# A change to a kernel

A Trainium2 kernel in raw Bass. Each change is traced through the code before it is run; then its result is given, and at the end why.

## The inputs

The reference program's inputs, by name, type and shape:

~~~text
x: float32 [8, 128, 256]
ctx_2048: float32 [8, 128, 256]
mask_BxS2_bk0: bool [8, 128]
g_xattn: float32 [4]
g_ffn: float32 [4]
L0_xattn_Wq: float32 [256, 256]
L0_xattn_Wk: float32 [256, 256]
L0_xattn_Wv: float32 [256, 256]
L0_ffn_w_gate: float32 [1024, 256]
L0_ffn_w_up: float32 [1024, 256]
L0_ffn_w_down: float32 [256, 1024]
L1_xattn_ln_w: float32 [256]
L1_xattn_ln_b: float32 [256]
L1_xattn_wq: float32 [2048, 256]
L1_xattn_wq_scale: float32 []
L1_xattn_q_in_scale: float32 [256]
L1_xattn_wqx: float32 [2048, 256]
L1_xattn_wqx_scale: float32 []
L1_xattn_qx_in_scale: float32 [256]
L1_xattn_wk: float32 [1024, 256]
L1_xattn_wk_scale: float32 []
L1_xattn_k_in_scale: float32 [256]
L1_xattn_wv: float32 [1024, 256]
L1_xattn_wv_scale: float32 []
L1_xattn_v_in_scale: float32 [256]
L1_xattn_w_kv_x: float32 [2048, 256]
L1_xattn_qln_w: float32 [128]
L1_xattn_qln_b: float32 [128]
L1_xattn_kln_w: float32 [128]
L1_xattn_kln_b: float32 [128]
L1_xattn_qxln_w: float32 [128]
L1_xattn_qxln_b: float32 [128]
L1_xattn_kxln_w: float32 [128]
L1_xattn_kxln_b: float32 [128]
L1_xattn_wproj: float32 [256, 4096]
L1_xattn_proj_w_scale: float32 []
L1_xattn_proj_in_scale: float32 []
L1_xattn_proj_smooth: float32 [4096]
L1_ffn_ln1_w: float32 [256]
L1_ffn_ln2_w: float32 [256]
L1_ffn_Wq: float32 [256, 256]
L1_ffn_Wk: float32 [256, 256]
L1_ffn_Wv: float32 [256, 256]
L1_ffn_Wo: float32 [256, 256]
L1_ffn_A: float32 [256, 16]
L1_ffn_B: float32 [16, 1024]
L1_ffn_W_in_base: float32 [1024, 256]
L1_ffn_W_up_base: float32 [1024, 256]
L1_ffn_W_down: float32 [256, 1024]
L2_xattn_Wq: float32 [256, 256]
L2_xattn_bq: float32 [256]
L2_xattn_Wkv: float32 [256, 512]
L2_xattn_bkv: float32 [512]
L2_xattn_Wp: float32 [256, 256]
L2_xattn_bp: float32 [256]
L2_ffn_gate_w: float32 [256, 8]
L2_ffn_w1: float32 [8, 256, 128]
L2_ffn_b1: float32 [8, 128]
L2_ffn_w2: float32 [8, 128, 256]
L2_ffn_b2: float32 [8, 256]
L2_ffn_shared_w1: float32 [256, 256]
L2_ffn_shared_b1: float32 [256]
L2_ffn_shared_w2: float32 [256, 256]
L2_ffn_shared_b2: float32 [256]
L3_ffn_SU_ug: float32 [256]
L3_ffn_SU_dp: float32 [1024]
L3_ffn_Wscale_ug: float32 [2048]
L3_ffn_Wscale_dp: float32 [256]
L3_ffn_W_up: float32 [1024, 256]
L3_ffn_W_gate: float32 [1024, 256]
L3_ffn_W_down: float32 [256, 1024]
~~~

## The kernel

This version passes the check below. Parts that the changes do not touch are left out, as marked.

~~~python
from contextlib import ExitStack
import concourse.bass as bass
from concourse import mybir
ALU = mybir.AluOpType
ACT = mybir.ActivationFunctionType
AX = mybir.AxisListType
F32 = mybir.dt.float32
BF16 = mybir.dt.bfloat16
F16 = mybir.dt.float16
U8 = mybir.dt.uint8
U16 = mybir.dt.uint16
P = 128
NB = 8
D = 256
KC = D // P
G = 2
STEPS = NB // G
# ... lines 18 to 22 left out
    def __init__(self, sem, per=1):
        self.sem, self.per, self.base = sem, per, 0
    def at(self, i, g, k=0):
        return self.nth(i, G * k + g)
    def nth(self, i, n):
        return i * (G * self.per) + (self.base + n + 1)
class StepFlag(Flag):
    def at(self, i, k=0):
        return i * self.per + (self.base + k + 1)
class Chain:
    def __init__(self, eng, sem):
        self.eng, self.sem, self.n = eng, sem, 0
    def link(self, ins):
        ins.then_inc(self.sem, 1)
        self.n += 1
        self.eng.wait_ge(self.sem, self.n)
# ... lines 39 to 49 left out
def program(nc, t, out, layers=8):
    with ExitStack() as ctx:
# ... lines 52 to 55 left out
        def flag(name, per=1):
            return Flag(sem(name), per)
        def step_flag(name, per=1):
            return StepFlag(sem(name), per)
        def follow(earlier, per=1):
            f = Flag(earlier.sem, per)
            f.base = earlier.base + NB * earlier.per
            return f
        X = sb("X", [P, NB, D])
        xn = sb("xn", [P, G, D])
        xT = sb("xT", [P, KC, G, P])
# ... lines 67 to 69 left out
        small = sb("small", [P, G, 112])
        eps5 = sb("eps5", [P, 1])
        minus_half = sb("minus_half", [P, 96])
        ident = sb("ident", [P, P])
        ident_b = sb("ident_b", [P, P], BF16)
# ... lines 75 to 80 left out
        PS = ctx.enter_context(nc.psum_tensor("PS", [P, NB, 512], F32))
        def bank(g, n):
            return PS[:, 4 * g + n, :]
        def banks(g, n):
            return PS[:, 4 * g + n:4 * g + n + 2, :].rearrange("p a b -> p (a b)")
# ... lines 86 to 120 left out
        xT_ready = flag("xT_ready")
# ... lines 122 to 126 left out
        def norm_stats(ch, i, units=range(G)):
# ... lines 128 to 130 left out
        def norm_vector(dve, ch, i, again=None):
# ... lines 132 to 142 left out
        def norm_gpsimd(pool, ch, i, units=range(G)):
# ... lines 144 to 155 left out
        def norm_scalar(act, i):
            for g in range(G):
                act.wait_ge(xnT_done.sem, xnT_done.at(i, g))
                nc.scalar.copy(xT[:, :, g, :], bank(g, 0)[:, 0:D].rearrange("p (k t) -> p k t", k=KC)).then_inc(xT_ready.sem, 1)
# ... lines 160 to 175 left out
        def load_weights(sp, n):
            for dst, name in LOADS[n]:
                src = t[name]
                if src.shape[0] == 1:
                    src = src.broadcast_to(dst.shape)
                sp.dma_start(dst, src).then_inc(weights_in[3 if n == "3 attention" else n], 16)
        HA, DA = 32, 8
# ... lines 183 to 244 left out
        def A_tensor(pe):
# ... lines 246 to 250 left out
            def projections(i, u):
# ... lines 252 to 258 left out
                pe.wait_ge(xT_ready.sem, xT_ready.nth(i, u))
# ... lines 260 to 300 left out
                    last = nc.tensor.transpose(PS[:, 4 + half, m * P:(m + 1) * P], A_[half]["oT"][:, m, :], ident[:])
# ... lines 302 to 328 left out
        def A_scalar(act, ch):
            def feature_major(i, u):
                act.wait_ge(xnT_done.sem, xnT_done.nth(i, u))
                nc.scalar.copy(xT[:, :, u % G, :], PS[:, PREP[0], 0:D].rearrange("p (k t) -> p k t", k=KC)).then_inc(xT_ready.sem, 1)
            def squares(i, u):
# ... lines 334 to 337 left out
                nc.scalar.copy(A_[g]["v1"][:, :, 0:DA], PS[:, PREP[1], D:2 * D].rearrange("p (h d) -> p h d", h=HA)).then_inc(A_vs.sem, 1)
            def turned(i, u):
                for n, name in enumerate(("qT", "kT")):
                    act.wait_ge(A_turned.sem, A_turned.nth(i, 4 * u + 2 * n))
                    nc.scalar.copy(A_[u % G][name][:, 0:4, :].rearrange("p a b -> p (a b)"), PS[:, PREP[0], :]).then_inc(A_turned_act.sem, 1)
            def exps(i, u, half):
                r = 2 * u + half
                for j in range(4):
# ... lines 346 to 348 left out
                    nc.scalar.activation(A_[half]["p"][:, j].rearrange("p a b -> p (a b)"), PS[:, j, :], ACT.Exp,
                                         scale=DA ** -0.5).then_inc(A_exp.sem, 1)
# ... lines 351 to 373 left out
        def normed_batch(dve, i, u):
            dve.wait_ge(rstd_ready.sem, rstd_ready.nth(i, u))
            nc.vector.tensor_scalar(xn[:, u % G, :], X[:, i * G + u, :], moments[:, u % G, 0:1], rstd[:, u % G, :],
                                    ALU.subtract, ALU.mult).then_inc(xn_ready.sem, 1)
        def A_vector(dve, ch):
# ... lines 379 to 393 left out
                nc.vector.tensor_copy(A_[u % G][("qT", "kT")[n]][:, 4:8, :].rearrange("p a b -> p (a b)"),
                                      PS[:, PREP[1], :]).then_inc(A_turned_dve.sem, 1)
# ... lines 396 to 405 left out
            def out_T(i, u, half):
                dve.wait_ge(A_pv.sem, A_pv.nth(i, 2 * u + half))
                nc.vector.tensor_copy(A_[half]["oT"].rearrange("p a b -> p (a b)"), PS[:, 4 + half, :]).then_inc(A_oTs.sem, 1)
# ... lines 409 to 441 left out
        def add_to_x(dve, ch, b, res, scale):
            nc.vector.scalar_tensor_tensor(X[:, b, :], res, scale, X[:, b, :], ALU.mult, ALU.add).then_inc(x_done.sem, 1)
# ... lines 444 to 459 left out
        for g in range(G):
            w, n_ = work[:, g, :], 0
            B_[g]["q"], n_ = view(w, n_, D, dt=BF16)
            B_[g]["qT"], n_ = view(w, n_, KC, P, dt=BF16)
# ... lines 464 to 466 left out
            B_[g]["hT"], n_ = view(w, n_, FC, P)
            B_[g]["hq"], n_ = view(w, n_, FF, dt=BF16)
            B_[g]["hqT"], n_ = view(w, n_, FC, P, dt=BF16)
        B_sum = sem("B_sum_C_bound")
# ... lines 471 to 477 stand in the diff
        B_silu = flag("B_silu")
        B_h = flag("B_h")
        B_hturned = flag("B_hturned")
        B_hT = flag("B_hT")
# ... lines 482 to 486 left out
        WEIGHT_USERS.add((1, 4))
        def B_weight_sums(dve, ch):
            dve.wait_ge(weights_in[1], weights_sent[1])
            for n in range(3):
                last = nc.vector.tensor_reduce(B_wscale[:, 0, n:n + 1], wB[n].rearrange("p a b -> p (a b)"), AX.X, ALU.add,
                                               apply_absolute_value=True)
            last.then_inc(B_sum, 1)
        def B_weight_total(pe, dst):
            pe.wait_ge(B_sum, 1)
            nc.tensor.matmul(dst, ones[:], B_wscale[:, 0, 0:3], start=True, stop=True).then_inc(B_total, 1)
        def B_quantise_weights(dve, ch, total):
# ... lines 498 to 500 left out
            for n in range(3):
                w = wB[n].rearrange("p a b -> p (a b)")
                ch.link(nc.vector.tensor_scalar(w, w, B_wscale[:, 1, n:n + 1], MAGIC, ALU.mult, ALU.add))
                ch.link(nc.vector.tensor_scalar(w, w, MAGIC, 1.0, ALU.subtract, ALU.min))
# ... lines 505 to 508 left out
        B_GATE, B_UP, B_HT, B_HAD = 0, 2, 4, 6
        B_DOWN = 5
        two = lambda n: PS[:, n:n + 2, :].rearrange("p a b -> p (a b)")
        def B_tensor(pe):
# ... lines 513 to 517 left out
            def rotate_x(i, u):
                pe.wait_ge(xT_ready.sem, xT_ready.nth(i, u))
# ... lines 520 to 522 left out
            def gate_and_up(i, u):
                g = u % G
                pe.wait_ge(B_q.sem, B_q.nth(i, u))
                dst = PS[:, 0, 0:P].bitcast(BF16)
# ... lines 527 to 533 left out
                            last = nc.tensor.matmul(PS[:, at + n, :], B_[g]["qT"][:, k, :], qB[w][:, k, n * 512:(n + 1) * 512],
                                                    start=k == 0, stop=k == KC - 1)
# ... lines 536 to 540 left out
            def slot(ch, i, u, ahead):
# ... lines 542 to 558 left out
                dst = PS[:, B_HT, :].bitcast(BF16)
# ... lines 560 to 567 left out
        def B_scalar(act, ch):
            def x_T(i, u):
                act.wait_ge(xnT_done.sem, xnT_done.nth(i, u))
                nc.scalar.copy(xT[:, :, u % G, :], PS[:, 0, 0:D].rearrange("p (k t) -> p k t", k=KC)).then_inc(xT_ready.sem, 1)
            def q_T(i, u):
                g = u % G
                act.wait_ge(B_qturned.sem, B_qturned.nth(i, u))
                nc.scalar.copy(B_[g]["qT"].rearrange("p a b -> p (a b)"), PS[:, 0, 0:P].bitcast(BF16)).then_inc(B_qT.sem, 1)
            def silu(i, u):
                g = u % G
                act.wait_ge(B_gateup.sem, B_gateup.nth(i, u))
                nc.scalar.activation(B_[g]["silu"], two(B_GATE), ACT.Silu, scale=small[:, g, 4:5]).then_inc(B_silu.sem, 1)
# ... lines 580 to 583 left out
            def slot(ch, i, u, ahead):
# ... lines 585 to 590 left out
                nc.scalar.copy(B_[g]["hT"].rearrange("p a b -> p (a b)"), two(B_HT)).then_inc(B_hT.sem, 1)
# ... lines 592 to 604 left out
                nc.scalar.copy(B_[g]["hqT"].rearrange("p a b -> p (a b)"), PS[:, B_HT, :].bitcast(BF16)).then_inc(B_hqT.sem, 1)
# ... lines 606 to 610 left out
        def quantize(ch, g, src, scaled, whole, norm, done, at, scales):
# ... lines 612 to 619 left out
            nc.vector.tensor_scalar(whole, scaled, MAGIC, 127.0, ALU.subtract, ALU.min).then_inc(done, 1)
        def B_vector(dve, ch):
            def quantise_x(ch, i, u):
# ... lines 623 to 628 left out
                quantize(ch, g, PS[:, 1, 0:D], B_[g]["h"][:, 0:D], B_[g]["q"], 1.0 / 16, B_q.sem, 0, scales)
# ... lines 630 to 805 left out
        last_step = lambda i: isinstance(i, int) and i == STEPS - 1
# ... lines 807 to 822 left out
        def C_squares(act, ch, n):
# ... lines 824 to 826 left out
            for m in range(2):
                col_ = {4: 4, 5: 6}[n] + m if n >= 4 else 8 + 2 * n + m
                src = late[:, 2048 * n + 1024 * m:2048 * n + 1024 * m + 1024]
# ... lines 830 to 873 left out
        def C_high(act, ch, n):
# ... lines 875 to 883 left out
            nc.scalar.copy(parts(n)[:, 0, :], w).then_inc(C_high_done.sem, 1)
# ... lines 885 to 895 left out
        def C_proj_high(act, n):
# ... lines 897 to 900 left out
            nc.scalar.activation(proj_part(n, 0).rearrange("p a b -> p (a b)"), proj_source(n), ACT.Copy,
                                 scale=scale5[:, 0, 4:5]).then_inc(C_proj_high_done.sem, 1)
        def C_proj_low(dve, n):
            dve.wait_ge(C_proj_high_done.sem, C_proj_high_done.nth(0, n))
            nc.vector.scalar_tensor_tensor(proj_part(n, 1).rearrange("p a b -> p (a b)"), proj_source(n), scale5[:, 0, 4:5],
                                           proj_part(n, 0).rearrange("p a b -> p (a b)"), ALU.mult, ALU.subtract).then_inc(C_proj_low_done.sem, 1)
        def C_low(dve, n):
            dve.wait_ge(C_high_done.sem, C_high_done.nth(0, n))
            nc.vector.tensor_tensor(parts(n)[:, 1, :], source(n), parts(n)[:, 0, :], ALU.subtract).then_inc(C_low_done.sem, 1)
        def C_prepare(ch):
# ... lines 911 to 913 left out
            for cross, at, n in ((0, 0, 0), (1, 0, 1), (0, 4, 2)):
                sq, w_ln, scale = square[:, cross, at:at + 4], c_head[:, 4 * cross + at // 2:4 * cross + at // 2 + 1], scalar[:, n:n + 1]
# ... lines 916 to 930 left out
        def C_vector(dve, ch):
# ... lines 932 to 981 left out
            def extra(ch, i, n):
# ... lines 983 to 1013 left out
        def C_gpsimd(pool, ch):
# ... lines 1015 to 1032 left out
            def extra(ch, i, n):
# ... lines 1034 to 1042 left out
        def C_scalar(act, ch):
            def feature_major(i):
                act.wait_ge(xnT_done.sem, xnT_done.at(i, G - 1))
                for g in range(G):
                    for k in range(KC):
                        at = (g * KC + k) * P
                        last = nc.scalar.activation(xT[:, k, g, :], PS[:, VBANK, at:at + P], ACT.Identity,
                                                    scale=c_ln_w[:, k:k + 1], bias=c_ln_b[:, k:k + 1])
# ... lines 1051 to 1070 left out
            def v_out(ch, i, u):
                if brings_kv(u):
# ... lines 1073 to 1078 left out
                    nc.scalar.activation(flat(C_[g]["v"][:, (r // 2) % 2]), PS[:, VBANK, :], ACT.Copy,
                                         scale=scalar[:, 3:4] if r < 4 else 1.0).then_inc(C_v.sem, 1)
# ... lines 1081 to 1102 left out
                nc.scalar.copy(flat(C_[u % G]["pT"]), PS[:, PBANK, :]).then_inc(C_pT.sem, 1)
            def extra(ch, i, n):
# ... lines 1105 to 1108 left out
        def C_tensor(pe):
# ... lines 1110 to 1190 left out
                    last = nc.tensor.matmul(PS[:, SBANK, h * P:(h + 1) * P], c["qT"][:, h, :], c["kT"][:, 2 * (r % 2) + h // 2, :],
                                            start=True, stop=True)
# ... lines 1193 to 1223 left out
            def extra(ch, i, n):
# ... lines 1225 to 1231 left out
        DD = 16
# ... lines 1233 to 1288 left out
        TBANK_D, OBANK_D, GATE, UP, DOWN, MISC = 2, 3, 4, 5, 6, 7
# ... lines 1290 to 1296 left out
        for engine in (1, 2, 3):
# ... lines 1298 to 1311 left out
        def D_vector(dve, ch):
            def body(ch, i, s):
# ... lines 1314 to 1319 left out
                if s is not None:
# ... lines 1321 to 1326 left out
                    for g in range(G):
                        dve.wait_ge(D_rstd2.sem, D_rstd2.at(s, g))
                        nc.vector.tensor_scalar(D_xb[:, g, :], xn[:, g, :], rstd[:, g, :], None, ALU.mult).then_inc(xn_ready.sem, 1)
# ... lines 1330 to 1348 left out
                def forward(n):
                    if i is not None and n in (2, 5):
                        product(2 if n == 2 else 3)
                    if s is not None and n == 6:
                        dve.wait_ge(xT_ready.sem, xT_ready.at(s, G - 1))
# ... lines 1354 to 1379 left out
        def D_scalar(act, ch):
            def body(ch, i, s):
# ... lines 1382 to 1388 left out
                if s is not None:
                    act.wait_ge(xnT_done.sem, xnT_done.at(s, G - 1))
                    src = PS[:, MISC, :].rearrange("p (k x) -> p k x", k=KC)
# ... lines 1392 to 1394 left out
                    last.then_inc(xT_ready.sem, G)
                    act.wait_ge(D_qkv.sem, D_qkv.at(s))
                    nc.scalar.copy(D_qk.rearrange("p n t x -> p (n t x)"), PS[:, 0:4, :].rearrange("p a b -> p (a b)"))
                    nc.scalar.copy(D_v[:, :, :, 0:DD], PS[:, MISC, :].rearrange("p (g h d) -> p g h d", g=G, h=16)).then_inc(D_qkvs.sem, 1)
                if i is not None:
                    silu(1)
                def units(n):
                    if s is None:
                        return
                    if n < D_UNITS:
# ... lines 1405 to 1408 left out
                        for tt in range(4):
                            m = 4 * j + tt
                            last = nc.scalar.activation(D_p[:, n % 4, tt, :], PS[:, n % 2, tt * P:(tt + 1) * P], ACT.Exp,
                                                        scale=DD ** -0.5, bias=small[:, g, m:m + 1], accum_out=small[:, g, 16 + m:17 + m])
                        last.then_inc(D_exp.sem, 1)
                    if 0 <= n - 2 < D_UNITS:
# ... lines 1415 to 1418 left out
                        nc.scalar.copy(D_pT[:, u % 2].rearrange("p a b -> p (a b)"), PS[:, TBANK_D, :]).then_inc(D_pTs.sem, 1)
                    if n - 3 in (3, 7):
                        g = (n - 3) // 4
                        act.wait_ge(D_pv.sem, D_pv.at(s, n - 3))
                        nc.scalar.copy(D_oT[:, :, g, :], PS[:, OBANK_D, :].rearrange("p (t q) -> p t q", t=4)).then_inc(D_oTs.sem, 1)
# ... lines 1424 to 1428 left out
            nc.scalar.copy(D_turned_o.rearrange("p a b -> p (a b)"), PS[:, GATE:GATE + 2, :].rearrange("p a b -> p (a b)")).then_inc(D_folded, 1)
# ... lines 1430 to 1432 left out
        def D_tensor(pe):
            pair = lambda src, k: src[:, k].rearrange("p g t -> p (g t)")
            def body(ch, i, s):
# ... lines 1436 to 1451 left out
                def gate(c):
                    if c == 0:
                        pe.wait_ge(D_prods.sem, D_prods.at(i))
                    for f in range(2):
                        dst, at = PS[:, GATE, f * D:(f + 1) * D], (2 * c + f) * P
# ... lines 1457 to 1484 left out
                if s is not None:
                    pe.wait_ge(xT_ready.sem, xT_ready.at(s, G - 1))
# ... lines 1487 to 1554 left out
        HE, DE, TE = 16, 16, 8
        ROWS = 64
        n_ = LATE_4
        wE = {}
# ... lines 1559 to 1561 left out
        E_bias, n_ = view(late, n_, 4 * D)
        LOADS[4].append((E_bias, "E_bias"))
        LATE_5 = n_
        E_kT, _ = view(early, 0, TE, NB * P, dt=BF16)
        E_vs = sb("E_vs", [P, 2, D])
        E_v, _ = view(work[:, 0, :], 4096, NB, D)
        E_vq, _ = view(work[:, 1, :], 5120, NB, D, dt=BF16)
        E_ = [{} for _ in range(G)]
        for g in range(G):
            w, n_ = work[:, g, :], 0
            E_[g]["stack"], n_ = view(w, n_, HE, 4, DE, dt=BF16)
            E_[g]["qT"], n_ = view(w, n_, TE, P, dt=BF16)
            E_[g]["t"], n_ = view(w, n_, D)
            E_[g]["u"], n_ = view(w, n_, D)
            E_[g]["e"], n_ = view(w, n_, 1024)
            E_[g]["pb"], n_ = view(w, n_, 1024, dt=BF16)
            E_[g]["pT"], n_ = view(w, n_, NB, P, dt=BF16)
            E_[g]["oT"], n_ = view(w, n_, KC, P)
            k_, at_ = E_[g]["e"], 0
            E_[g]["kstack"], at_ = view(k_, at_, HE, 4, DE, dt=BF16)
            E_[g]["kt"], at_ = view(k_, at_, D)
            E_[g]["ku"], at_ = view(k_, at_, D)
        assert n_ <= 4096
        E_vsum, n_ = view(work[:, 1, :], 4096, D)
        ones_b, n_ = view(work[:, 1, :], n_, P, dt=BF16)
        E_kv = flag("E_kv")
        E_kvread = follow(A_sq)
        E_kt = follow(A_qkv)
        E_khi = follow(A_vs)
        E_ku = follow(A_normed)
        E_kmid = follow(A_exp)
        E_vsummed = follow(A_scores)
        E_vmax = follow(A_pv)
# ... lines 1595 to 1599 left out
        E_qread = flag("E_qread")
        E_outread = flag("E_outread")
        E_qstack = flag("E_qstack")
        E_qturned = flag("E_qturned")
        E_qTs = flag("E_qTs")
        E_scores = flag("E_scores", HE)
        E_max = flag("E_max", HE)
        E_exp = flag("E_exp", HE)
        E_pb = flag("E_pb", HE)
        E_pturned = flag("E_pturned", HE)
# ... lines 1610 to 1615 stand in the diff
        WEIGHT_USERS.add((4, 4))
        heads16 = lambda v: v.rearrange("p (h d) -> p h d", h=16)
        over_d = lambda v: v.unsqueeze(2).broadcast_to([P, HE, DE])
        def E_before_sync(sp):
            with sp.Fori(0, STEPS) as i:
                ctx_sync(sp, i)
            ctx_base[0] += STEPS
        def E_before_tensor(pe, ch):
            def project_kv(b):
# ... lines 1625 to 1628 left out
                for k in range(KC):
                    last = nc.tensor.matmul(bank(g, 0), ctxT[:, g, k, :], wE["kv"][:, k, :], start=k == 0, stop=k == KC - 1)
                last.then_inc(E_kv.sem, 1)
            def turn_kstack(b):
# ... lines 1633 to 1636 left out
                for tt in range(TE):
                    last = nc.tensor.transpose(bank(g, 2).bitcast(BF16)[:, tt * P:(tt + 1) * P],
                                               E_[g]["kstack"][:, 2 * tt:2 * tt + 2].rearrange("p a b c -> p (a b c)"), ident_b[:])
                last.then_inc(E_kturned.sem, 1)
            pe.wait_ge(x_done.sem, 4 * NB)
            for b in range(NB + G):
                if b < NB:
                    project_kv(b)
                if b >= G:
# ... lines 1646 to 1657 stand in the diff
                g = b % G
                act.wait_ge(E_kt.sem, E_kt.nth(0, b))
                if b >= G:
                    act.wait_ge(E_kturned.sem, E_kturned.nth(0, b - G))
                nc.scalar.copy(E_[g]["kstack"][:, :, 0, :], heads16(E_[g]["kt"])).then_inc(E_khi.sem, 1)
            def middle(b):
                g = b % G
                act.wait_ge(E_ku.sem, E_ku.nth(0, b))
                nc.scalar.copy(E_[g]["kstack"][:, :, 1, :], heads16(E_[g]["ku"])).then_inc(E_kmid.sem, 1)
            def k_T(b):
                g = b % G
                act.wait_ge(E_kturned.sem, E_kturned.nth(0, b))
                nc.scalar.copy(E_kT.rearrange("p t (b k) -> p t b k", b=NB)[:, :, b, :],
                               bank(g, 2).bitcast(BF16).rearrange("p (t k) -> p t k", t=TE)).then_inc(E_kTs.sem, 1)
            for b in range(NB + G):
                if b < NB:
                    high(b)
                if b >= G:
                    k_T(b - G)
                if 0 <= b - 1 < NB:
# ... lines 1678 to 1686 stand in the diff
            ch.link(nc.vector.reciprocal(r, s))
        def E_before_vector(dve, ch):
            def rounded_k(b):
                g = b % G
                e = E_[g]
# ... lines 1692 to 1694 left out
                nc.vector.tensor_tensor(E_v[:, b, :], bank(g, 0)[:, D:2 * D], E_bias[:, 2 * D:3 * D], ALU.add).then_inc(ctx_read[g], 1)
                read = nc.vector.tensor_tensor(e["kt"], bank(g, 0)[:, 0:D], E_bias[:, D:2 * D], ALU.add)
# ... lines 1697 to 1701 left out
                ch.link(nc.vector.tensor_scalar(e["kt"], e["kt"], MAGIC, MAGIC, ALU.add, ALU.subtract))
                nc.vector.tensor_tensor(heads16(e["kt"]), heads16(e["kt"]), over_d(s), ALU.mult).then_inc(E_kt.sem, 1)
            def less_high(b):
                e = E_[b % G]
# ... lines 1706 to 1708 left out
                nc.vector.tensor_tensor(heads16(e["ku"]), heads16(e["kt"]), e["kstack"][:, :, 0, :], ALU.subtract).then_inc(E_ku.sem, 1)
            def less_middle(b):
                e = E_[b % G]
                dve.wait_ge(E_kmid.sem, E_kmid.nth(0, b))
                nc.vector.tensor_tensor(e["kstack"][:, :, 2, :], heads16(e["ku"]), e["kstack"][:, :, 1, :], ALU.subtract).then_inc(E_kstack.sem, 1)
            for g in range(G):
                ch.mark(nc.vector.memset(E_[g]["kstack"][:, :, 3, :], 0.0))
                ch.mark(nc.vector.memset(E_[g]["stack"][:, :, 3, :], 0.0))
            ch.mark(nc.vector.memset(ones_b, 1.0))
            ch.restart()
            norm_stats(ch, 0)
            for b in range(NB + G):
                if b < NB:
                    rounded_k(b)
                if b == NB - 1:
                    nc.vector.tensor_reduce(E_vs[:, 1, :], E_v.rearrange("p b d -> p d b"), AX.X, ALU.max,
                                            apply_absolute_value=True).then_inc(E_vmax.sem, 1)
                if b >= G:
                    less_middle(b - G)
                if 0 <= b - 1 < NB:
                    less_high(b - 1)
                if b == 0:
# ... lines 1731 to 1737 stand in the diff
        def E_values(dve, ch):
            dve.wait_ge(E_vall, 1)
            ch.link(nc.vector.tensor_scalar(E_vs[:, 0, :], E_vs[:, 0, :], 1.0 / 127, 1e-8, ALU.mult, ALU.max))
            ch.link(nc.vector.reciprocal(E_vs[:, 1, :], E_vs[:, 0, :]))
            ch.link(nc.vector.tensor_tensor(E_v, E_v, E_vs[:, 1, :].unsqueeze(1).broadcast_to([P, NB, D]), ALU.mult))
            nc.vector.tensor_scalar(E_vq, E_v, MAGIC, MAGIC, ALU.add, ALU.subtract).then_inc(prepared, 1)
# ... lines 1744 to 1748 left out
        E_UNITS, E_DEPTH = HE * G, 8
# ... lines 1750 to 1753 left out
        def E_slots(ch, i, slots, stages):
            for n in slots:
                what, g = piece(n)
                if last_step(i) and what in (E_X, E_Q, E_STACK):
                    what = None
                for lag, stage in stages:
                    if lag is None:
                        stage(ch, i, n, what, g)
                    elif n - lag >= 0 and not (last_step(i) and n - lag >= E_UNITS):
                        stage(ch, i, n - lag)
        def E_pipeline(eng, ch, first, stages):
            first(ch)
            E_slots(ch, 0, range(0, E_DEPTH), stages)
            if ch:
                ch.restart()
            with eng.Fori(0, STEPS - 1) as i:
                E_slots(ch, i, range(E_DEPTH, E_UNITS + E_DEPTH), stages)
                if ch:
# ... lines 1772 to 1791 stand in the diff
            def scores(ch, i, u):
# ... lines 1793 to 1810 stand in the diff
                elif what == E_PROJ:
                    pe.wait_ge(E_outread.sem, E_outread.at(i, g))
                elif not last_step(i):
                    read = {E_X: xT_ready, E_Q: E_qread, E_STACK: E_qTs, None: None}[what]
# ... lines 1815 to 1889 stand in the diff
                if n == E_DEPTH and not last_step(i):
                    norm_gpsimd(pool, ch, i + 1)
            E_pipeline(pool, ch, lambda ch: None, [(None, extra)])
        def E_normed_x(dve, i):
            for g in range(G):
# ... lines 1895 to 1903 stand in the diff
            ch.link(nc.vector.tensor_scalar(e["t"], e["t"], DE ** -0.5, None, ALU.mult))
            s, r = small[:, g, 96:112], small[:, g, 16:32]
            step_of(ch, e["t"], s, r)
            ch.link(nc.vector.tensor_tensor(heads16(e["u"]), heads16(e["t"]), over_d(r), ALU.mult))
            for part in range(3):
                last = nc.vector.tensor_scalar(e["stack"][:, :, part, :], heads16(e["u"]), MAGIC, MAGIC, ALU.add, ALU.subtract)
            last.then_inc(E_qstack.sem, 1)
        def E_switch(ch, i, g):
            ch.mark(nc.vector.tensor_copy(small[:, g, 0:16], small[:, g, 96:112]))
            ch.link(nc.vector.tensor_scalar(small[:, g, 32:48], small[:, g, 96:112], -1.0, None, ALU.mult))
        def E_vector(dve, ch):
            def maximum(ch, i, u):
                h, g = head_of(u), u % G
# ... lines 1917 to 1923 stand in the diff
                h, g = head_of(u), u % G
                dve.wait_ge(E_exp.sem, E_exp.nth(i, u))
                if u >= G:
                    dve.wait_ge(E_pturned.sem, E_pturned.nth(i, u - G))
                nc.vector.tensor_scalar(E_[g]["pb"], E_[g]["e"], MAGIC, MAGIC - 1.0, ALU.add, ALU.subtract).then_inc(E_pb.sem, 1)
                if h == HE - 1:
                    ch.link(nc.vector.reciprocal(small[:, g, 16:32], small[:, g, 64:80]))
# ... lines 1931 to 1952 stand in the diff
                    return
                if n == E_DEPTH:
                    norm_stats(ch, i + 1)
                if n == E_DEPTH + 2:
# ... lines 1957 to 1963 stand in the diff
        n_ = LATE_5
        wF = {}
        for name, a, w in (("gate", KC, NE), ("w1", KC, NE * P), ("w2", NE, D), ("sw1", KC, D), ("sw2", KC, D)):
            wF[name], n_ = view(late, n_, a, w)
# ... lines 1968 to 1992 left out
        WEIGHT_USERS.add((5, 2))
        F_acc = flag("F_acc")
        def F_vector(dve, ch):
# ... lines 1996 to 2000 left out
            def route(ch, s):
# ... lines 2002 to 2013 left out
                for g in range(G):
# ... lines 2015 to 2023 left out
                    nc.vector.scalar_tensor_tensor(lo[g], one[g], sm, lo[g], ALU.mult, ALU.add).then_inc(F_gates.sem, 1)
            def body(ch, i, s):
                if s is not None:
                    norm_vector(dve, ch, s)
                if i is not None:
                    for g in range(G):
                        dve.wait_ge(F_shared.sem, F_shared.at(i, g))
                        nc.vector.tensor_copy(F_[g]["acc"], bank(g, 0)[:, 0:D]).then_inc(F_acc.sem, 1)
# ... lines 2032 to 2055 left out
        def F_scalar(act, ch):
            def body(ch, i, s):
                if i is not None:
# ... lines 2059 to 2064 left out
                    for g in range(G):
                        act.wait_ge(F_gturned.sem, F_gturned.at(i, g))
                        nc.scalar.copy(F_[g]["gT"][0:NE, :], bank(g, 1)[0:NE, 0:P]).then_inc(F_gTs.sem, 1)
                if s is not None:
                    norm_scalar(act, s)
                    for g in range(G):
                        act.wait_ge(F_diff.sem, F_diff.at(s, g))
                        nc.scalar.activation(small[:, g, 57:58], small[:, g, 56:57], ACT.Exp).then_inc(F_ratio.sem, 1)
            D_pipeline(act, ch, body)
        HIDDEN = [bank(0, 2), bank(0, 3), bank(1, 2), bank(1, 3)]
        def F_tensor(pe):
# ... lines 2076 to 2088 left out
            def shared_out(i):
                for g in range(G):
                    pe.wait_ge(F_gates.sem, F_gates.at(i, g))
                    nc.tensor.transpose(bank(g, 1)[0:NE, 0:P], small[:, g, 0:8], ident[:]).then_inc(F_gturned.sem, 1)
# ... lines 2093 to 2109 left out
            def body(ch, i, s):
# ... lines 2111 to 2121 left out
                if s is not None:
                    for g in range(G):
                        pe.wait_ge(xT_ready.sem, xT_ready.at(s, g))
# ... lines 2125 to 2163 left out
        def G_mask_rows(dve, ch):
# ... lines 2165 to 2167 left out
            nc.vector.tensor_scalar(flat(G_off), flat(G_on), 1.0, -16 * NEG, ALU.subtract, ALU.mult).then_inc(G_masked, 1)
            ch.mark(nc.vector.tensor_reduce(G_valid[:], G_on, AX.X, ALU.max))
        def G_vector(dve, ch):
# ... lines 2171 to 2173 left out
            for h in range(2):
                dve.wait_ge(rstd_ready.sem, rstd_ready.nth(0, HALF * h + HALF - 1))
                for b in range(HALF * h, HALF * h + HALF):
                    nc.vector.tensor_scalar(G_xn[:, b, :], X[:, b, :], G_moments[:, b, 0:1], G_rstd[:, b:b + 1],
                                            ALU.subtract, ALU.mult).then_inc(xn_ready.sem, 1)
# ... lines 2179 to 2197 left out
        def G_scalar(act, ch):
            for b in range(NB):
                act.wait_ge(xnT_done.sem, xnT_done.nth(0, b))
                nc.scalar.copy(G_xT[:, b, :], PS[:, b, 0:D]).then_inc(xT_ready.sem, 1)
            for b in range(NB):
# ... lines 2203 to 2205 left out
                if b:
                    act.wait_ge(G_pturned.sem, G_pturned.nth(0, b - 1))
                    nc.scalar.copy(G_pT[:, b - 1, :], PS[:, b - 1, 3 * P:4 * P]).then_inc(G_pT_done.sem, 1)
            act.wait_ge(G_pturned.sem, G_pturned.nth(0, NB - 1))
            nc.scalar.copy(G_pT[:, NB - 1, :], PS[:, NB - 1, 3 * P:4 * P]).then_inc(G_pT_done.sem, 1)
        def G_tensor(pe):
# ... lines 2212 to 2216 left out
            def scores(b):
                pe.wait_ge(xT_ready.sem, xT_ready.nth(0, b))
# ... lines 2219 to 2221 left out
            def turn_p(b):
                pe.wait_ge(G_exp.sem, G_exp.nth(0, b))
                nc.tensor.transpose(PS[:, b, 3 * P:4 * P], G_p[:, b, :], ident[:]).then_inc(G_pturned.sem, 1)
# ... lines 2225 to 2320 left out
        def H_scalar(act, ch):
            def body(ch, i, s):
                def silu(c):
                    act.wait_ge(H_gates.sem, H_gates.at(s, c))
                    for n in range(2):
                        last = nc.scalar.activation(H_silu[:, c % 2, n * D:(n + 1) * D], PS[:, H_GATE + c % 2, n * D:(n + 1) * D], ACT.Silu,
                                                    scale=H_gate[:, 2 * c + n:2 * c + n + 1])
                    last.then_inc(H_silus.sem, 1)
                if s is not None:
                    act.wait_ge(xnT_done.sem, xnT_done.at(s, G - 1))
                    for k in range(KC):
                        last = nc.scalar.activation(xT[:, k].rearrange("p g t -> p (g t)"), PS[:, H_X, k * D:(k + 1) * D], ACT.Copy,
                                                    scale=H_col[:, k:k + 1])
                    last.then_inc(xT_ready.sem, G)
                    act.wait_ge(H_rot.sem, H_rot.at(s))
                    nc.scalar.activation(H_rT.rearrange("p a b -> p (a b)"), PS[:, H_X, :], ACT.Copy, scale=1.0 / (16 * 64)).then_inc(H_rTs.sem, 1)
                    silu(0)
                    silu(1)
                if i is not None:
                    for c in range(CHUNKS):
                        act.wait_ge(H_turned.sem, H_turned.at(i, c))
                        nc.scalar.activation(H_yT[:, 2 * c:2 * c + 2].rearrange("p a b -> p (a b)"), PS[:, H_ROT + c % 2, :], ACT.Copy,
                                             scale=1.0 / (32 * 64)).then_inc(H_yTs.sem, 1)
# ... lines 2344 to 2348 left out
        def H_tensor(pe):
            def body(ch, i, s):
# ... lines 2351 to 2361 left out
                if s is not None:
# ... lines 2363 to 2368 left out
                    pe.wait_ge(xT_ready.sem, xT_ready.at(s, G - 1))
# ... lines 2370 to 2581 left out
~~~

## The check

Each version is built for the chip and then run in the instruction-level simulator with its race detector on. The run must end, and the outputs must be finite and agree with the reference within bounds. A version can fail by a data race, a semaphore race, a deadlock, NaN or inf, wrong values, a read of memory that it has not written, or a refusal by the build. The simulator fills memory that was never written with NaN and refuses most reads of bytes that still belong to an earlier tile.

## Change 1, to the kernel above

~~~diff
--- before.py
+++ after.py
@@ -471,7 +471,7 @@
         B_total = sem("B_total")
         B_quantised = sem("B_quantised")
         B_had = flag("B_had_C_vp")
-        B_q = flag("B_q")
+        B_q = flag("B_q_E_oread")
         B_qturned = flag("B_qturned")
         B_qT = flag("B_qT")
         B_gateup = flag("B_gateup")
@@ -1610,6 +1610,7 @@
         E_pT = flag("E_pT", HE)
         E_pv = flag("E_pv", HE)
         E_o = flag("E_o")
+        E_oread = follow(B_q)
         E_oturned = flag("E_oturned")
         E_oTs = flag("E_oTs")
         E_out = flag("E_out")
@@ -1646,12 +1647,12 @@
                     turn_kstack(b - G)
                 if b == 1:
                     for g in range(G):
-                        E_turn_x(pe, 0, g)
+                        E_turn_x(pe, 0, g, bank(g, 1))
                 if b == 2:
                     for g in range(G):
-                        E_project_q(pe, 0, g)
+                        E_project_q(pe, 0, g, bank(g, 1))
                 if b in (4, 5):
-                    E_turn_stack(pe, 0, b - 4)
+                    E_turn_stack(pe, 0, b - 4, bank(b - 4, 1))
             pe.wait_ge(E_kTs.sem, E_kTs.nth(0, NB - 1))
         def E_before_scalar(act, ch):
             def high(b):
@@ -1678,9 +1679,9 @@
                     middle(b - 1)
                 if b == 0:
                     for g in range(G):
-                        E_x_T(act, 0, g)
+                        E_x_T(act, 0, g, bank(g, 1))
                 if b in (4, 5):
-                    E_q_T(act, 0, b - 4)
+                    E_q_T(act, 0, b - 4, bank(b - 4, 1))
         def step_of(ch, x, s, r):
             ch.link(nc.vector.tensor_reduce(s, heads16(x), AX.X, ALU.max, apply_absolute_value=True))
             ch.link(nc.vector.tensor_scalar(s, s, 1.0 / 127, 1e-8, ALU.mult, ALU.max))
@@ -1731,7 +1732,7 @@
                     E_normed_x(dve, 0)
                 if b == 2:
                     for g in range(G):
-                        E_read_q(dve, 0, g)
+                        E_read_q(dve, 0, g, bank(g, 1))
                 if b in (3, 4):
                     E_quantised_q(dve, ch, 0, b - 3)
                     E_switch(ch, 0, b - 3)
@@ -1772,20 +1773,26 @@
                     ch.restart()
             E_slots(ch, STEPS - 1, range(E_DEPTH, E_UNITS + E_DEPTH), stages)
         head_of = lambda u: (u % E_UNITS) // G
-        def E_turn_x(pe, i, g):
+        E_S = lambda u: 2 * ((u % E_UNITS) % 3)
+        E_T, E_O = PS[:, 6, :], PS[:, 7, :]
+        scores_of = lambda u: PS[:, E_S(u):E_S(u) + 2, :].rearrange("p a b -> p (a b)")
+        def bank_used(u):
+            v = u % E_UNITS
+            return u - (3 if v >= 3 else 5 if v == 2 else 2)
+        def E_turn_x(pe, i, g, dst):
             pe.wait_ge(xn_ready.sem, xn_ready.at(i, g))
             for k in range(KC):
-                last = nc.tensor.transpose(bank(g, 1)[:, k * P:(k + 1) * P], xn[:, g, k * P:(k + 1) * P], ident[:])
+                last = nc.tensor.transpose(dst[:, k * P:(k + 1) * P], xn[:, g, k * P:(k + 1) * P], ident[:])
             last.then_inc(xnT_done.sem, 1)
-        def E_project_q(pe, i, g):
+        def E_project_q(pe, i, g, dst):
             pe.wait_ge(xT_ready.sem, xT_ready.at(i, g))
             for k in range(KC):
-                last = nc.tensor.matmul(bank(g, 1)[:, 0:D], xT[:, k, g, :], wE["q"][:, k, :], start=k == 0, stop=k == KC - 1)
+                last = nc.tensor.matmul(dst[:, 0:D], xT[:, k, g, :], wE["q"][:, k, :], start=k == 0, stop=k == KC - 1)
             last.then_inc(E_q.sem, 1)
-        def E_turn_stack(pe, i, g):
+        def E_turn_stack(pe, i, g, dst):
             pe.wait_ge(E_qstack.sem, E_qstack.at(i, g))
             for tt in range(TE):
-                last = nc.tensor.transpose(bank(g, 1).bitcast(BF16)[:, tt * P:(tt + 1) * P],
+                last = nc.tensor.transpose(dst.bitcast(BF16)[:, tt * P:(tt + 1) * P],
                                            E_[g]["stack"][:, 2 * tt:2 * tt + 2].rearrange("p a b c -> p (a b c)"), ident_b[:])
             last.then_inc(E_qturned.sem, 1)
         def E_tensor(pe):
@@ -1793,18 +1800,18 @@
                 h, g = head_of(u), u % G
                 if h == 0:
                     pe.wait_ge(E_qTs.sem, E_qTs.nth(i, g + G * (u // E_UNITS)))
-                if u >= G:
-                    pe.wait_ge(E_exp.sem, E_exp.nth(i, u - G))
+                if bank_used(u) >= 0:
+                    pe.wait_ge(E_exp.sem, E_exp.nth(i, bank_used(u)))
                 r = slice(ROWS * (h % 2), ROWS * (h % 2) + ROWS)
                 for n in range(2):
-                    last = nc.tensor.matmul(bank(g, 2 + n), E_[g]["qT"][r, h // 2, :], E_kT[r, h // 2, n * 512:(n + 1) * 512],
+                    last = nc.tensor.matmul(PS[:, E_S(u) + n, :], E_[g]["qT"][r, h // 2, :], E_kT[r, h // 2, n * 512:(n + 1) * 512],
                                             start=True, stop=True)
                 last.then_inc(E_scores.sem, 1)
             def turn(ch, i, u):
                 g = u % G
                 pe.wait_ge(E_pb.sem, E_pb.nth(i, u))
-                if u >= G:
-                    pe.wait_ge(E_pT.sem, E_pT.nth(i, u - G))
+                if u:
+                    pe.wait_ge(E_pT.sem, E_pT.nth(i, u - 1))
                 what, _ = piece(u + 2)
                 if what == E_OT:
                     pe.wait_ge(E_oTs.sem, E_oTs.at(i, g))
@@ -1815,75 +1822,77 @@
                     if read:
                         pe.wait_ge(read.sem, read.at(i + 1, g))
                 for b in range(NB):
-                    last = nc.tensor.transpose(bank(g, 1).bitcast(BF16)[:, b * P:(b + 1) * P], E_[g]["pb"][:, b * P:(b + 1) * P], ident_b[:])
+                    last = nc.tensor.transpose(E_T.bitcast(BF16)[:, b * P:(b + 1) * P], E_[g]["pb"][:, b * P:(b + 1) * P], ident_b[:])
                 last.then_inc(E_pturned.sem, 1)
             def weigh(ch, i, u):
                 h, g = head_of(u), u % G
                 if u == 0:
                     pe.wait_ge(prepared, PREPARED[4])
                     for b in range(NB):
-                        last = nc.tensor.matmul(bank(1, 0)[:, D:2 * D], ones_b, E_vq[:, b, :], start=b == 0, stop=b == NB - 1)
+                        last = nc.tensor.matmul(E_O[:, D:2 * D], ones_b, E_vq[:, b, :], start=b == 0, stop=b == NB - 1)
                     last.then_inc(E_vsummed.sem, 1)
-                if u == 1:
                     pe.wait_ge(E_vsummed.sem, E_vsummed.nth(0, 1))
                 pe.wait_ge(E_pT.sem, E_pT.nth(i, u))
                 if u >= E_UNITS and h == 0:
-                    pe.wait_ge(E_o.sem, E_o.at(i, g))
+                    pe.wait_ge(E_oread.sem, E_oread.at(i, G - 1))
                 for b in range(NB):
-                    last = nc.tensor.matmul(bank(g, 0)[:, h * DE:(h + 1) * DE], E_[g]["pT"][:, b, :], E_vq[:, b, h * DE:(h + 1) * DE],
+                    last = nc.tensor.matmul(E_O[:, g * D + h * DE:g * D + (h + 1) * DE], E_[g]["pT"][:, b, :], E_vq[:, b, h * DE:(h + 1) * DE],
                                             start=b == 0, stop=b == NB - 1)
                 last.then_inc(E_pv.sem, 1)
             def extra(ch, i, n, what, g):
                 if what is None:
                     return
-                if not (last_step(i) and n - 4 >= E_UNITS):
-                    pe.wait_ge(E_pT.sem, E_pT.nth(i, n - 4))
+                pe.wait_ge(E_pT.sem, E_pT.nth(i, min(n - 3, E_UNITS - 1) if last_step(i) else n - 3))
                 if what == E_X:
-                    E_turn_x(pe, i + 1, g)
+                    E_turn_x(pe, i + 1, g, E_T)
                 if what == E_Q:
-                    E_project_q(pe, i + 1, g)
+                    E_project_q(pe, i + 1, g, E_T)
                 if what == E_STACK:
-                    E_turn_stack(pe, i + 1, g)
+                    E_turn_stack(pe, i + 1, g, E_T)
                 if what == E_OT:
                     pe.wait_ge(E_o.sem, E_o.at(i, g))
+                    if g:
+                        pe.wait_ge(E_oTs.sem, E_oTs.at(i, g - 1))
                     for k in range(KC):
-                        last = nc.tensor.transpose(bank(g, 1)[:, k * P:(k + 1) * P], E_[g]["t"][:, k * P:(k + 1) * P], ident[:])
+                        last = nc.tensor.transpose(E_T[:, k * P:(k + 1) * P], E_[g]["t"][:, k * P:(k + 1) * P], ident[:])
                     last.then_inc(E_oturned.sem, 1)
                 if what == E_PROJ:
-                    pe.wait_ge(E_oTs.sem, E_oTs.at(i, g))
+                    pe.wait_ge(E_oTs.sem, E_oTs.at(i, G - 1))
+                    if g:
+                        pe.wait_ge(E_outread.sem, E_outread.at(i, g - 1))
                     for k in range(KC):
-                        last = nc.tensor.matmul(bank(g, 1)[:, 0:D], E_[g]["oT"][:, k, :], wE["p"][:, k, :], start=k == 0, stop=k == KC - 1)
+                        last = nc.tensor.matmul(E_T[:, 0:D], E_[g]["oT"][:, k, :], wE["p"][:, k, :], start=k == 0, stop=k == KC - 1)
                     last.then_inc(E_out.sem, 1)
             E_pipeline(pe, None, lambda ch: None, [(None, extra), (0, scores), (3, weigh), (2, turn)])
-        def E_x_T(act, i, g):
+        def E_x_T(act, i, g, src):
             act.wait_ge(xnT_done.sem, xnT_done.at(i, g))
-            nc.scalar.copy(xT[:, :, g, :], bank(g, 1)[:, 0:D].rearrange("p (k t) -> p k t", k=KC)).then_inc(xT_ready.sem, 1)
-        def E_q_T(act, i, g):
+            nc.scalar.copy(xT[:, :, g, :], src[:, 0:D].rearrange("p (k t) -> p k t", k=KC)).then_inc(xT_ready.sem, 1)
+        def E_q_T(act, i, g, src):
             act.wait_ge(E_qturned.sem, E_qturned.at(i, g))
-            nc.scalar.copy(E_[g]["qT"].rearrange("p a b -> p (a b)"), bank(g, 1).bitcast(BF16)).then_inc(E_qTs.sem, 1)
+            nc.scalar.copy(E_[g]["qT"].rearrange("p a b -> p (a b)"), src.bitcast(BF16)).then_inc(E_qTs.sem, 1)
         def E_scalar(act, ch):
             def p_T(ch, i, u):
                 g = u % G
                 act.wait_ge(E_pturned.sem, E_pturned.nth(i, u))
                 if u >= G:
                     act.wait_ge(E_pv.sem, E_pv.nth(i, u - G))
-                nc.scalar.copy(E_[g]["pT"].rearrange("p a b -> p (a b)").bitcast(F32), bank(g, 1)).then_inc(E_pT.sem, 1)
+                nc.scalar.copy(E_[g]["pT"].rearrange("p a b -> p (a b)").bitcast(F32), E_T).then_inc(E_pT.sem, 1)
             def exps(ch, i, u):
                 h, g = head_of(u), u % G
                 act.wait_ge(E_max.sem, E_max.nth(i, u))
                 if u >= G:
                     act.wait_ge(E_pb.sem, E_pb.nth(i, u - G))
-                nc.scalar.activation(E_[g]["e"], banks(g, 2), ACT.Exp, scale=small[:, g, h:h + 1],
+                nc.scalar.activation(E_[g]["e"], scores_of(u), ACT.Exp, scale=small[:, g, h:h + 1],
                                      bias=small[:, g, 48 + h:49 + h], accum_out=small[:, g, 64 + h:65 + h]).then_inc(E_exp.sem, 1)
             def extra(ch, i, n, what, g):
                 if what == E_X:
-                    E_x_T(act, i + 1, g)
+                    E_x_T(act, i + 1, g, E_T)
                 if what == E_STACK:
                     act.wait_ge(E_scores.sem, E_scores.nth(i, E_UNITS - G + g))
-                    E_q_T(act, i + 1, g)
+                    E_q_T(act, i + 1, g, E_T)
                 if what == E_OT:
                     act.wait_ge(E_oturned.sem, E_oturned.at(i, g))
-                    nc.scalar.copy(E_[g]["oT"].rearrange("p a b -> p (a b)"), bank(g, 1)[:, 0:D]).then_inc(E_oTs.sem, 1)
+                    nc.scalar.copy(E_[g]["oT"].rearrange("p a b -> p (a b)"), E_T[:, 0:D]).then_inc(E_oTs.sem, 1)
             E_pipeline(act, ch, lambda ch: None, [(2, exps), (3, p_T), (None, extra)])
         def E_gpsimd(pool, ch):
             def extra(ch, i, n, what, g):
@@ -1895,9 +1904,9 @@
                 dve.wait_ge(rstd_ready.sem, rstd_ready.at(i, g))
                 nc.vector.tensor_scalar(xn[:, g, :], X[:, i * G + g, :], moments[:, g, 0:1], rstd[:, g, :],
                                         ALU.subtract, ALU.mult).then_inc(xn_ready.sem, 1)
-        def E_read_q(dve, i, g):
+        def E_read_q(dve, i, g, src):
             dve.wait_ge(E_q.sem, E_q.at(i, g))
-            nc.vector.tensor_tensor(E_[g]["t"], bank(g, 1)[:, 0:D], E_bias[:, 0:D], ALU.add).then_inc(E_qread.sem, 1)
+            nc.vector.tensor_tensor(E_[g]["t"], src[:, 0:D], E_bias[:, 0:D], ALU.add).then_inc(E_qread.sem, 1)
         def E_quantised_q(dve, ch, i, g):
             e = E_[g]
             dve.wait_ge(E_qread.sem, E_qread.at(i, g))
@@ -1917,7 +1926,7 @@
                 if u >= E_UNITS and h == 0:
                     E_switch(ch, i, g)
                 dve.wait_ge(E_scores.sem, E_scores.nth(i, u))
-                ch.link(nc.vector.tensor_reduce(small[:, g, 80:81], banks(g, 2), AX.X, ALU.max))
+                ch.link(nc.vector.tensor_reduce(small[:, g, 80:81], scores_of(u), AX.X, ALU.max))
                 nc.vector.tensor_scalar(small[:, g, 48 + h:49 + h], small[:, g, 80:81], small[:, g, 32 + h:33 + h],
                                         5.541263545158426, ALU.mult, ALU.add).then_inc(E_max.sem, 1)
             def whole(ch, i, u):
@@ -1931,22 +1940,25 @@
             def reads(ch, i, n, what, g):
                 if what == E_PROJ:
                     dve.wait_ge(E_out.sem, E_out.at(i, g))
-                    nc.vector.tensor_tensor(E_[g]["u"], bank(g, 1)[:, 0:D], E_bias[:, 3 * D:4 * D], ALU.add).then_inc(E_outread.sem, 1)
+                    nc.vector.tensor_tensor(E_[g]["u"], E_T[:, 0:D], E_bias[:, 3 * D:4 * D], ALU.add).then_inc(E_outread.sem, 1)
                     dve.wait_ge(E_outread.sem, E_outread.at(i, g))
                     add_to_x(dve, ch, i * G + g, E_[g]["u"], gates[:, 0, 2:3])
                 if what == E_Q:
-                    E_read_q(dve, i + 1, g)
+                    E_read_q(dve, i + 1, g, E_T)
                 if n == G:
                     E_values(dve, ch)
-                if n == G + 2:
+                if n == G + 1:
                     dve.wait_ge(E_vsummed.sem, E_vsummed.nth(0, 0))
-                    nc.vector.tensor_copy(E_vsum, bank(1, 0)[:, D:2 * D]).then_inc(E_vsummed.sem, 1)
+                    nc.vector.tensor_copy(E_vsum, E_O[:, D:2 * D]).then_inc(E_vsummed.sem, 1)
             def extra(ch, i, n, what, g):
-                if n in (E_UNITS + 2, E_UNITS + 3):
-                    b = n - E_UNITS - 2
+                if n == E_UNITS + 3:
+                    dve.wait_ge(E_pv.sem, E_pv.at(i, G - 1, HE - 1))
+                    for b in range(G):
+                        nc.vector.tensor_tensor(E_[b]["t"], E_O[:, b * D:(b + 1) * D], E_vsum, ALU.subtract).then_inc(E_oread.sem, 1)
+                if n in (E_UNITS + 3, E_UNITS + 4):
+                    b = n - E_UNITS - 3
                     e = E_[b]
-                    dve.wait_ge(E_pv.sem, E_pv.at(i, b, HE - 1))
-                    ch.link(nc.vector.tensor_tensor(e["t"], bank(b, 0)[:, 0:D], E_vsum, ALU.subtract))
+                    dve.wait_ge(E_oread.sem, E_oread.at(i, b))
                     ch.link(nc.vector.tensor_tensor(heads16(e["t"]), heads16(e["t"]), over_d(small[:, b, 16:32]), ALU.mult))
                     nc.vector.tensor_tensor(e["t"], e["t"], E_vs[:, 0, :], ALU.mult).then_inc(E_o.sem, 1)
                 if last_step(i):
@@ -1957,7 +1969,7 @@
                     E_normed_x(dve, i + 1)
                 if n in (E_Q + 3, E_Q + 6):
                     E_quantised_q(dve, ch, i + 1, (n - E_Q) // 3 - 1)
-            E_pipeline(dve, ch, lambda ch: None, [(None, reads), (2, whole), (None, extra), (0, maximum)])
+            E_pipeline(dve, ch, lambda ch: None, [(2, whole), (None, reads), (None, extra), (0, maximum)])
         LOOPS[4] = (None, E_tensor, E_scalar, E_gpsimd, E_vector)
         SUB.append((None, None, None, None, None))
         NE = 8
~~~

### Trace

1. The hunks in order.
- The `B_q` semaphore is renamed `B_q_E_oread`, and `E_oread = follow(B_q)` is added.
- `E_before_*`: the helpers gain a bank argument, always `bank(g, 1)`, so PS banks 1 and 5 as before.
- New `E_S`, `E_T` (bank 6), `E_O` (bank 7), `scores_of` and `bank_used`. Scores rotate over bank pairs 0-1, 2-3 and 4-5.
- `turn`, `weigh` and PE `extra` use one transpose bank and one output bank, with changed waits.
- ACT and DVE read the new banks. The vsum copy moves from slot 4 to slot 3.
- The output read moves to slot 35 for both units, and the remaining work to slots 35 and 36.
- The DVE stage order becomes whole, reads, extra, maximum.

2. Semaphore values. `follow` gives base 0 + 8·1 = 8. `B_q` is a Flag with per 1, counted once per unit, so it ends B at 8. `E_oread.at(i,g)` = 2i+8+g+1, giving 9 and 10 in step 0 and 15 and 16 in step 3. Each step issues two DVE increments, so the counts agree. The old name `B_q` shows no other sharer, in a file that often puts sharers in the name (`B_had_C_vp`).

3. Does `bank_used` name the true previous user? For v≥3 it is u-3. For u=32 (v=0, banks 0-1) it is 30, and 30%3=0. For u=33 it is 31, and 31%3=1. For u=34 it is 34-5=29, and 29%3=2. For u=35 it is 32. At the start u=0,1,2 give -2,-1,-3, so no wait; u=3 gives 0. `if bank_used(u) >= 0` is right in every case. The exp follows `E_max`, so the DVE read of that pair is finished too.

4. First use of the banks after the prologue.
- scores(0) writes banks 0 and 1. Bank 1 was last read by `E_q_T(act, 0, 0, ...)`, and scores(0) waits for `E_qTs.nth(0, 0)`.
- Bank 0 was read by rounded_k(6) on DVE. PE passes `E_kTs.nth(0, NB - 1)`, which needs k_T(7), hence turn_kstack(7). Its own wait is left out, but the data is written by less_middle(7), later on DVE than both reads of rounded_k(7). DVE is strict FIFO by the Trainium skill's PSUM page, and the reads feed linked operations.
- scores(1) writes banks 2 and 3; k_T(6) is covered by the same wait. scores(2) writes banks 4 and 5; scores(1) already waited for `E_qTs` of g=1.
- Bank 6 was read by k_T(7), which is covered. Bank 7 is not used in this prologue's printed lines.

5. The vsum exchange. At slot 3 PE runs scores(3), which waits for exp(0) (ACT slot 2), then weigh(0): it waits for `prepared` (DVE slot 2), issues the sum, and waits for `E_vsummed.nth(0, 1)`. DVE slot 3 runs whole(1), needing exp(1) from the head of ACT slot 3 and max(1), then reads with `n == G + 1`, which is 3. The copy arrives, and PE goes on. There is no cycle. E_O columns 256-511 are not rewritten until weigh(1), after the copy.

6. Accumulation in bank 7. Every group opens with `start=b == 0` and closes after 8 matmuls before the next opens. By the Trainium skill's PSUM page a start clears bits over the whole bank but not data, so finished columns survive. Both units can therefore share the bank.

7. The transpose bank. turn(u) waits for `E_pT.nth(i, u - 1)`, which frees bank 6 from the last copy. `extra` at slot n follows turn(n-3), and waits for pT(n-3). The later turn(n-2) waits for the reader of the piece in slot n: `E_oTs`, `E_outread`, xT_ready, E_qread or E_qTs. So two pieces in neighbouring slots are separated.

8. The last step has no turn for u≥32, that is from slot 34. What separates the pieces there? `E_pT` up to 31 is waited for through `min`. E_OT g=1 waits for `E_oTs.at(i, g - 1)`, E_PROJ waits for `E_oTs.at(i, G - 1)`, and E_PROJ g=1 waits for `E_outread.at(i, g - 1)`. All reuses are covered.

9. A general slot as a cycle check. ACT slot n first does exp(n-2), needing max(n-2) and pb(n-4). Then p_T(n-3) needs turn(n-3) from PE slot n-1 and pv(n-5) from slot n-2. PE extra(n) needs that p_T, then scores(n) needs exp(n-3), or exp(n-5) at n=34, or exp(n-2) at n=32,33, which heads ACT slot n. DVE whole(n-2) needs exp(n-2), then reads need PE extra(n), and maximum(n) needs scores(n). PE turn(n-2) needs pb(n-2) and the DVE read of slot n, both ahead of maximum(n). Every edge points backward.

10. The switch at slot 35. DVE: whole(33), reads, then `E_pv.at(i, G - 1, HE - 1)`, which is unit 31, weighed in PE slot 34. PE slot 34 needs nothing later than pb(32), DVE slot 34. PE weigh(32) in slot 35 waits for `E_oread.at(i, G - 1)`, given before DVE's maximum(35). This closes. The output bank is not rewritten during either DVE read.

11. E_o(0) now comes at DVE slot 35 and E_o(1) at 36. Would PE ask sooner? The definition of `piece` and E_OT is left out. E_OT g=0 at slot 35 or later works, since DVE extra(35) needs only PE slot 34. At slot 34 it would hang. Likewise the wait on `E_oTs` of G-1 in E_PROJ needs both E_OT pieces before the first E_PROJ. No printed line decides either; both remain open, not established.

12. Scratch lifetime. `small[16:32]` is set by the reciprocals at slots 32 and 33 and read at 35 and 36. `step_of` writes it for E_STACK, whose qT scores(32) and scores(33) need, so that comes earlier. `E_switch` at slot 32 follows whole(30), which waited for exp(30); the move of whole keeps it ahead of maximum. `e["t"]` is read after `E_oread.at(i, b)` and the rest is linked. vsum was ordered long before through PE.

13. Operand rules. One PSUM input per DVE operation (`E_O` with SBUF `E_vsum`); `scores_of` spans two banks, as `banks` did; each matmul stays within one bank (512, 256 or 16 columns). `E_T.bitcast(BF16)` holds 1024 elements, equal to NB·P. These are legal.

14. Weighing. The riskiest new access is the single output bank reused by weigh(32), closed by `pe.wait_ge(E_oread.sem, E_oread.at(i, G - 1))`. The remaining risk is a hang from the unseen E_OT slots. No printed line leads to a fault, so the forecast is a pass.

Verdict before the run: it passes the check (chance of passing: 82 in 100).

### Result

The version passed the check. It also gave the right result on a Trainium2 chip.

## Why change 1 passed

A near version failed with a data race:

~~~text
PsumBankConflict: PSUM bank conflict (core 0): PE WRITE(PS) and the earlier Activation READ(PS) both use PSUM bank 6, partitions 0-31, and nothing orders them: the earlier instruction is Activation instruction #1766 and engine PE is only synchronized with Activation instructions through #1765.
Prior Instruction I-2879 : ACT TensorCopy wait:S[E_oturned]>=7 out=[dt.float32@work_set+3584:[[12288, 128], [1, 256]]] in=[dt.float32@PS_set+3072:[[4096, 128], [1, 256]]]  update:S[E_oTs]++1
[cut]
~~~

From that version to this one:

~~~diff
--- before.py
+++ after.py
@@ -1852,9 +1852,13 @@
                 if what == E_OT:
                     pe.wait_ge(E_o.sem, E_o.at(i, g))
+                    if g:
+                        pe.wait_ge(E_oTs.sem, E_oTs.at(i, g - 1))
                     for k in range(KC):
                         last = nc.tensor.transpose(E_T[:, k * P:(k + 1) * P], E_[g]["t"][:, k * P:(k + 1) * P], ident[:])
                     last.then_inc(E_oturned.sem, 1)
                 if what == E_PROJ:
-                    pe.wait_ge(E_oTs.sem, E_oTs.at(i, g))
+                    pe.wait_ge(E_oTs.sem, E_oTs.at(i, G - 1))
+                    if g:
+                        pe.wait_ge(E_outread.sem, E_outread.at(i, g - 1))
                     for k in range(KC):
                         last = nc.tensor.matmul(E_T[:, 0:D], E_[g]["oT"][:, k, :], wE["p"][:, k, :], start=k == 0, stop=k == KC - 1)
~~~

The weakest place is bank 6 in the last step. While later units are still being turned, `turn` waits for the reader of the neighbouring piece before `E_T` is written again. In the last step the condition `n - lag >= E_UNITS` stops `turn` from slot 34, and those waits go with it.

Two output transposes then share one bank. `pe.wait_ge(E_oTs.sem, E_oTs.at(i, g - 1))` holds the second until ACT has copied the first. The `E_oTs.at(i, G - 1)` wait holds the projection behind the second copy, and `E_outread.at(i, g - 1)` holds the second projection behind DVE's read.

The near version lacked these. Its message names the ACT copy with `wait:S[E_oturned]>=7`, which is `at(3, 0)`: last step, unit 0. PE was synchronized only through #1765, one short of that copy, #1766. The PE write is not printed; it is likely unit 1's output transpose, since the first projection already waited for `E_oTs.at(i, g)`. A race from the projection lines alone was not run.

The deciding rule, that nothing may leave PE and ACT unordered on one bank and quadrant, is in the message and in the Trainium skill's PSUM page, which makes such a collision a hardware error.

The trace in hindsight. The forecast was right. Step 8 decided it: it saw that `turn` ends at slot 34 in the last step and named the three waits that take over, which are the lines by which the near version differs. Steps 4 and 11 met left-out lines: the waits of `turn_kstack`, and the slots of E_OT and E_PROJ. Step 11 left open a hang from E_OT at slot 34 or from a first E_PROJ ahead of the second E_OT; the pass settles both for this build, and the chip run also completed correctly.

To carry over. When pieces that had a PSUM bank per unit are moved into one shared bank, check the last loop step, where skipped stages take their waits with them, for a wait on the other unit's reader before each write.
